# A change to a kernel

A Trainium2 kernel in Tile. Each change is traced through the code before it is run; then its result is given, and at the end why.

## The inputs

From the reference program:

~~~python
kernel_name = 'mk_gnn_ffn_d1_gnn_r8_61dbb5'
~~~

The reference program's inputs, by name, type and shape:

~~~text
x: float32 [1250, 512]
src: int32 [41250]
dst: int32 [41250]
L0_gnn_W1: float32 [128, 512]
L0_gnn_b1: float32 [128]
L0_gnn_W2: float32 [64, 128]
L0_gnn_b2: float32 [64]
L0_gnn_Wd1: float32 [128, 64]
L0_gnn_bd1: float32 [128]
L0_gnn_Wd2: float32 [256, 128]
L0_gnn_bd2: float32 [256]
L0_gnn_Wd3: float32 [512, 256]
L0_gnn_bd3: float32 [512]
L0_ffn_expert_weights: float32 [512, 2]
L0_ffn_expert_indices: int32 [512, 2]
L0_ffn_w1: float32 [8, 512, 256]
L0_ffn_w2: float32 [8, 256, 512]
~~~

## The kernel

This version passes the check below. Parts that the changes do not touch are left out, as marked.

~~~python
from contextlib import ExitStack
import concourse.bass as bass
import concourse.tile as tile
from concourse import mybir
from concourse.masks import make_identity
from concourse._compat import with_exitstack
F32 = mybir.dt.float32
F16 = mybir.dt.float16
BF16 = mybir.dt.bfloat16
U16 = mybir.dt.uint16
I32 = mybir.dt.int32
AF = mybir.ActivationFunctionType
OP = mybir.AluOpType
P = 128
LN_EPS = 1e-5
def kernel_body(tc, *args):
    nc = tc.nc
    with tc.tile_pool(name="flag", bufs=1) as pool:
        flag = pool.tile([1, 1], I32, name="flag")
        earlier = sorted_path(tc, flag, *args)
        missed = nc.values_load(flag[0:1, 0:1], min_val=0, max_val=1)
        with tc.If(missed == 1):
            general_path(tc, earlier, *args)
GN = 6
SL = 256
WIN = 896
GB = 8
SG = 16
LATE = 2
TW = 16
CAP = 160
SHARED = ((0, 1, 2, 3), (4, 5, 6, 7))
LAYER = (4, 6, 8, 10, 12)
# ... lines 34 to 56 left out
):
    nc = tc.nc
    N, D = x.shape
    E = src.shape[0]
    HID = W1T.shape[1]
    LAT = W2T.shape[1]
    D1 = Wd1T.shape[1]
    D2 = Wd2T.shape[1]
    NT = (N + P - 1) // P
    KD = D // P
    K2 = D2 // P
    TOK, TOPK = ew.shape
    TT = TOK // P
    NE, _, FF = w1.shape
    KF = FF // P
    assert HID == P and D1 == P and D == 512 and TOK == 512 and 2 * LAT == P
    NG = (N + GN - 1) // GN
    LASTG = (NG - 1) // SG * SG
    CG = (NG + 1) // 2
    NK = GN * NT
    HT = SL // P
    assert HT == 2 and CG <= P and NT <= TW and GB * NK <= 512
    assert LATE * NT % 4 == 0 and NK % 4 == 0
    def rows(t):
        return min(P, N - t * P)
    NF = N // P
    chunks = [(c, min(512, N - c)) for c in range(0, N, 512)]
    WAHEAD = 3
    MORE = 2
    REST = CAP - P
    ST = NE + len(SHARED)
    share_of = {e: b for b, es in enumerate(SHARED) for e in es}
    assert TOPK == 2 and REST == 32 and KF * CAP <= 512
    assert sorted(share_of) == list(range(NE)) and all(len(es) * REST <= P for es in SHARED)
    ctx.enter_context(tc.manual_schedule())
    const = ctx.enter_context(tc.tile_pool(name="const", bufs=1))
    big = ctx.enter_context(tc.tile_pool(name="big", bufs=1))
    wring = ctx.enter_context(tc.tile_pool(name="wring", bufs=WAHEAD))
    work = ctx.enter_context(tc.tile_pool(name="work", bufs=2))
    dram = ctx.enter_context(tc.tile_pool(name="dram", bufs=1, space=bass.MemoryType.DRAM))
    held = ctx.enter_context(tc.tile_pool(name="held", bufs=len(chunks), space=bass.MemoryType.PSUM))
    graph_only = ctx.enter_context(ExitStack())
    graph = graph_only.enter_context(tc.tile_pool(name="graph", bufs=1))
    ohp = graph_only.enter_context(tc.tile_pool(name="ohp", bufs=3))
    accs = graph_only.enter_context(tc.tile_pool(name="accs", bufs=2, space=bass.MemoryType.PSUM))
    mixed = graph_only.enter_context(tc.tile_pool(name="mixed", bufs=3, space=bass.MemoryType.PSUM))
    def held_bank(name):
        return held.tile([P, 512], F32, tag="held", name=name)
    def bank(name):
        return mixed.tile([P, 512], F32, tag="mixed", name=name)
# ... lines 107 to 109 left out
    win = graph.tile([CG, 2, WIN], I32)
    rest = []
    for c in range(2):
        starts = [min(max(slope * (c * CG + p) - half, 0), last) for p in range(CG)]
        inner = [p for p in range(CG) if 0 < starts[p] < last]
        lo, hi = inner[0], inner[0] + len(inner) // 16 * 16
        cuts = sorted({0, lo, hi, inner[-1] + 1, CG})
        for a, b in zip(cuts[:-1], cuts[1:]):
# ... lines 118 to 127 left out
    for to, of in rest:
        nc.scalar.dma_start(out=to, in_=of)
    xs = big.tile([P, NT, D], F32)
    W1s = const.tile([P, KD, HID], F32)
    SOON = 5
    def load_x(t, q):
        return q.dma_start(out=xs[: rows(t), t, :], in_=x[t * P : t * P + rows(t)]).ins
    for t in range(SOON):
        load_x(t, nc.sync)
        if t == 0:
            nc.sync.dma_start(out=W1s, in_=W1T.rearrange("(k p) f -> p k f", p=P))
    ews = const.tile([P, TT, TOPK], F32)
    eis = const.tile([P, TT, TOPK], I32)
    nc.sync.dma_start(out=eis, in_=ei.rearrange("(t p) k -> p t k", p=P))
    nc.sync.dma_start(out=ews, in_=ew.rearrange("(t p) k -> p t k", p=P))
    gi = const.tile([CG, 2], F32)
# ... lines 144 to 146 left out
    iota_m = const.tile([P, P], F16)
# ... lines 148 to 150 left out
    iota_n = const.tile([P, GN, NT], F16)
# ... lines 152 to 159 left out
    ident = const.tile([P, P], F32)
    make_identity(nc, ident)
    node0 = const.tile([CG, 2], F32)
    nc.vector.tensor_scalar(node0, gi, float(GN), None, op0=OP.mult)
    first = const.tile([CG, 2], F32)
    nc.vector.tensor_scalar(first, gi, float(slope), float(half), op0=OP.mult, op1=OP.subtract)
    nc.vector.tensor_scalar(first, first, 0.0, float(last), op0=OP.max, op1=OP.min)
    lead = const.tile([CG, 2, 2], F32)
    nc.vector.tensor_scalar(lead[:, 0, :], gi, -float(GN), None, op0=OP.mult)
    nc.vector.tensor_scalar(lead[:, 1, :], gi, -float(GN * TW), None, op0=OP.mult)
    ones16 = const.tile([P, 1], F16)
    nc.vector.memset(ones16, 1.0)
    ones = const.tile([P, 1], F32)
    nc.vector.memset(ones, 1.0)
    eps = const.tile([P, 1], F32)
    nc.vector.memset(eps, LN_EPS)
    warm = const.tile([P, 1], F32)
    nc.scalar.activation(warm, eps, AF.Sqrt)
    ident16 = const.tile([P, P], F16)
    nc.vector.tensor_copy(ident16, ident)
    identb = const.tile([P, P], BF16)
    nc.vector.tensor_copy(identb, ident)
    mv = const.tile([P, NT, 2], F32)
    deg = const.tile([P, NT], F32)
    root = const.tile([P, NT], F32)
    dcol = const.tile([P, NT], F32)
    hs = graph.tile([P, NT, HID], F32)
    h2 = graph.tile([P, NT, LAT], F32)
    if NF < NT:
# ... lines 189 to 192 left out
        nc.vector.memset(deg[edge:, NF:], 0.0)
        nc.vector.memset(hs[edge:, NF, :], 0.0)
        nc.vector.memset(h2[edge:, NF, :], 0.0)
    lates = [graph.tile([P, SG, NK], F16, name=f"on1_{i}") for i in range(3)]
    for late in lates:
        nc.vector.memset(late, 0.0)
    iota_d = graph.tile([P, 2, HT * CG, GN], F16)
# ... lines 200 to 205 left out
    less = const.tile([CG, 2], F32)
    begin = const.tile([CG, 2], I32)
    sg = graph.tile([CG, 2, SL], I32)
    dg = graph.tile([CG, 2, SL], I32)
    gathers = []
    winh = win.bitcast(U16).rearrange("p c (w two) -> p c w two", two=2)
    for c in range(2):
        junk = graph.tile([CG, WIN], F16, tag="junk", name=f"junk{c}")
# ... lines 214 to 222 left out
        nc.vector.tensor_scalar(
# ... lines 224 to 227 left out
            op0=OP.add,
            op1=OP.min,
        )
        for a, to in ((dst, dg), (src, sg)):
# ... lines 232 to 239 left out
    for t in range(SOON, NT):
        ins = load_x(t, nc.sync)
        if t == SOON:
            tc.add_manual_dep(
# ... lines 244 to 248 left out
    PER = 512 // HID
    products = [held_bank(f"ph{j}") for j in range((NT + PER - 1) // PER)]
    def statistics(t):
        r = rows(t)
        st = work.tile([P, 6], F32, tag="st", name=f"st{t}")
        nc.vector.bn_stats(st[:r], xs[:r, t, :])
        nc.vector.bn_aggr(mv[:r, t, :], st[:r])
    xTs = {}
    centered = {}
    def center(t):
        r = rows(t)
        centered[t] = work.tile([P, D], F32, tag="xc", name=f"xc{t}")
        nc.scalar.activation(
            centered[t][:r], xs[:r, t, :], AF.Identity, bias=mv[:r, t, 0:1], scale=-1.0
        )
    def turned(t):
        r = rows(t)
        if t not in centered:
            center(t)
        xc = centered.pop(t)
        pt = bank(f"pt{t}").rearrange("p (k r) -> p k r", k=KD)
        for k in range(KD):
            nc.tensor.transpose(pt[:, k, :r], xc[:r, k * P : (k + 1) * P], ident[:r, :r])
        xTs[t] = work.tile([P, KD, P], F32, tag="xT", name=f"xT{t}")
        nc.scalar.copy(xTs[t][:, :, :r], pt[:, :, :r])
    def product(t):
        r = rows(t)
        xT = xTs.pop(t)
        to = products[t // PER][:r, (t % PER) * HID : (t % PER + 1) * HID]
        for k in range(KD):
            nc.tensor.matmul(to, xT[:, k, :r], W1s[:, k, :], start=(k == 0), stop=(k == KD - 1))
    keys_m = graph.tile([P, 2 * CG, HT, 4], F16)
    keys_n = graph.tile([P, 2 * CG, HT, 4], F16)
    keys_d = graph.tile([P, 2, HT * CG, 2], F16)
    def keys(c):
        def new(dt, name):
            return graph.tile([CG, SL], dt, tag=name, name=f"{name}{c}")
        key_d = new(F16, "key_d")
        nc.scalar.activation(key_d, dg[:, c, :], AF.Identity, bias=lead[:, 0, c : c + 1])
        scaled = new(F32, "scaled")
        nc.scalar.activation(
            scaled, dg[:, c, :], AF.Identity, bias=lead[:, 1, c : c + 1], scale=float(TW)
        )
        return key_d, scaled
    def more_keys(c, key_d, scaled):
        def new(dt, name):
            return graph.tile([CG, SL], dt, tag=name, name=f"{name}{c}")
        hi7 = new(I32, "hi7")
        nc.vector.tensor_single_scalar(hi7, sg[:, c, :], 7, op=OP.logical_shift_right)
        key_m = new(F16, "key_m")
        nc.vector.scalar_tensor_tensor(
            key_m, hi7, float(-P), sg[:, c, :], op0=OP.mult, op1=OP.add
        )
        key_n = new(F16, "key_n")
        nc.vector.tensor_tensor(key_n, scaled, hi7, op=OP.add)
        return key_m, key_n, key_d
    def turn_keys(c, key_m, key_n, key_d):
        for key, to, name, copy in (
            (key_m, keys_m, "m", nc.scalar.copy),
            (key_n, keys_n, "n", nc.scalar.copy if c else nc.vector.tensor_copy),
            (key_d, keys_d, "d", nc.scalar.copy),
        ):
            pk = bank(f"pk{name}{c}")
            for h in range(HT):
                nc.tensor.matmul(
                    pk[:, h * CG : (h + 1) * CG],
                    key[:, h * P : (h + 1) * P],
                    ident16[:CG, :CG],
                    start=True,
                    stop=True,
                )
            view = pk[:, : HT * CG]
            if name == "d":
                copy(to[:, c], view.unsqueeze(2).broadcast_to([P, HT * CG, 2]))
            else:
                view = view.rearrange("p (h g) -> p g h", h=HT)
                copy(to[:, c * CG : (c + 1) * CG], view.unsqueeze(3).broadcast_to([P, CG, HT, 4]))
    line = dram.tile([NT * P], F32, name="line")
    drow = big.tile([P, N], F32)
    rrow = win.rearrange("p c w -> p (c w)").bitcast(F32)[0:1, :N]
    ohd = graph.tile([P, HT, 2 * CG, GN], F16)
    def degree_rows(c):
        nc.vector.tensor_tensor(
            ohd[:, :, c * CG : (c + 1) * CG].rearrange("p h g (a f) -> p h g a f", f=2),
            iota_d[:, c].rearrange("p (h g) (a f) -> p h g a f", h=HT, f=2),
            keys_d[:, c]
            .rearrange("p (h g) f -> p h g f", h=HT)
            .unsqueeze(3)
            .broadcast_to([P, HT, CG, GN // 2, 2]),
            op=OP.is_equal,
        )
    nodes = ohd.rearrange("p h g i -> p h (g i)")
    def degree_sums():
        pd = bank("pd")
        for t in range(NT):
# ... lines 344 to 352 left out
        for r, ts in ((P, slice(0, NF)), (rows(NT - 1), slice(NF, NT))):
            nc.scalar.activation(root[:r, ts], pd[:r, ts], AF.Sqrt, bias=ones[:r])
        for r, ts in ((P, slice(0, NF)), (rows(NT - 1), slice(NF, NT))):
            nc.scalar.copy(deg[:r, ts], pd[:r, ts])
    def degree_row():
        for c, w in chunks:
            pr = bank(f"pr{c}")
            for h in range(HT):
                nc.tensor.matmul(
                    pr[0:1, :w], ones16, nodes[:, h, c : c + w], start=(h == 0), stop=(h == HT - 1)
                )
            nc.scalar.activation(rrow[:, c : c + w], pr[0:1, :w], AF.Sqrt, bias=ones[0:1])
    def degree_inverse():
        nc.vector.reciprocal(dcol, root)
        nc.vector.tensor_mul(dcol2, dcol, dcol)
        nc.sync.dma_start(out=line.rearrange("(t p) -> p t", p=P), in_=dcol)
        nc.sync.dma_start(
            out=drow, in_=bass.AP(tensor=line.tensor, offset=line.offset, ap=[[0, P], [1, N]])
        )
    cuts = []
    slot = [0]
    def cut(h, parts, name, later=0):
        r, n = h.shape[0], h.free_size()
        low = work.tile([P, 512], F32, tag="low32", name=f"low{name}")[:r, :n]
        low = low.rearrange("p (a b) -> p a b", b=h.shape[2])
        nc.scalar.copy(parts[0], h)
        def middle():
            nc.vector.tensor_sub(low, h, parts[0])
            nc.scalar.copy(parts[1], low)
            cuts.append((slot[0], lambda: nc.vector.tensor_sub(parts[2], low, parts[1])))
        cuts.append((slot[0] + later, middle))
    def cut_on():
        ready = [c for c in cuts if c[0] < slot[0]][:2]
        for c in ready:
            cuts.remove(c)
            c[1]()
        slot[0] += 1
    hp = [graph.tile([P, NT, HID], BF16, name=f"hp{i}") for i in range(3)]
    scale = const.tile([P, NT], F32)
    dcol2 = const.tile([P, NT], F32)
    sd = const.tile([P, NT], F32)
    def deviations(a, b):
        nc.scalar.activation(sd[:, a:b], mv[:, a:b, 1], AF.Sqrt, bias=eps)
    def scales(a, b):
        nc.vector.reciprocal(scale[:, a:b], sd[:, a:b])
        nc.vector.scalar_tensor_tensor(
            scale[:, a:b], scale[:, a:b], -1.0, dcol[:, a:b], op0=OP.mult, op1=OP.mult
        )
    def scaled_parts(j):
        ts = range(j * PER, min(NT, (j + 1) * PER))
        for t in ts:
            r = rows(t)
            nc.scalar.mul(
                hs[:r, t, :],
                products[j][:r, (t - ts[0]) * HID : (t - ts[0] + 1) * HID],
                scale[:r, t : t + 1],
            )
        s = slice(ts[0], ts[-1] + 1)
        cut(hs[:, s, :], [q[:, s, :] for q in hp], f"h{j}", 1)
    T = big.tile([P, NT, NG * GN], BF16)
    supers = [(g, min(SG, NG - g)) for g in range(0, NG, SG)]
    def onehot(to, iota, key):
        n = iota.shape[1]
        j = key.shape[1]
        nc.vector.tensor_tensor(
            to.rearrange("p j (a f) -> p j a f", f=4),
            iota.rearrange("p (a f) -> p a f", f=4).unsqueeze(1).broadcast_to([P, j, n // 4, 4]),
            key.unsqueeze(2).broadcast_to([P, j, n // 4, 4]),
            op=OP.is_equal,
        )
    def source_rows(g0, ng):
        om = ohp.tile([P, SG * HT, P], F16, tag="om", name=f"om{g0}")
        km = keys_m.rearrange("p g h f -> p (g h) f")
        onehot(om[:, : ng * HT], iota_m, km[:, g0 * HT : (g0 + ng) * HT])
        return om
    def target_rows(g0, ng):
        on0 = ohp.tile([P, SG, NK], F16, tag="on0", name=f"on0_{g0}")
        onehot(on0[:, :ng], iota_n, keys_n[:, g0 : g0 + ng, 0, :])
        on1 = lates[g0 // SG % len(lates)]
        n0 = LATE * NT if g0 < LASTG else 0
        onehot(on1[:, :ng, n0:], iota_n[:, n0:], keys_n[:, g0 : g0 + ng, 1, :])
        return on0, on1
    def count(g0, ng, oh, at):
        om, on0, on1 = oh
        acc = accs.tile([P, 512], F32, tag="acc", name=f"acc{g0}")
# ... lines 438 to 452 left out
        )
    pieces = []
    def fill(n):
        for _ in range(min(n, len(pieces))):
            pieces.pop(0)()
    h1T = graph.tile([P, N], F32)
    h2hm = big.tile([P, NT, 2 * LAT], BF16)
    h2lo = big.tile([P, NT, LAT], BF16)
    def spread(ps, c, w, t, stationaries, start, stop, row0=0):
        r = rows(t)
        lo, hi = max(c, t * P), min(c + w, t * P + r)
        whole = [(s, m, T[:r, t, c : c + w], 0, w) for s, m in stationaries]
        loops = []
# ... lines 466 to 469 left out
        for i, (s, m, moving, a, b) in enumerate(order):
            nc.tensor.matmul(
# ... lines 472 to 474 left out
                start=start and i == 0,
                stop=stop and i == len(order) - 1,
            )
    def first_layer(c, w):
        box = {}
        def part(t):
            if t == 0:
                box["ps"] = bank(f"l1_{c}")
                nc.tensor.matmul(
                    box["ps"][:, :w], b1r, rrow[:, c : c + w], start=True, stop=False
                )
            spread(box["ps"], c, w, t, [(q, HID) for q in hp], False, t == NT - 1)
        def finish():
            nc.scalar.activation(h1T[:, c : c + w], box["ps"][:, :w], AF.Relu)
        def second():
# ... lines 490 to 501 left out
            s = slice(ts[0], ts[-1] + 1)
            cut(h2[:, s, :], [h2hm[:, s, :LAT], h2hm[:, s, LAT:], h2lo[:, s, :]], f"g{c}")
        pieces.extend([lambda t=t: part(t) for t in range(NT)])
        pieces.append(finish)
        pieces.append(second)
    sums = {}
    def second_parts(c, w, ts, thick):
        def part(t):
            if t == 0 and thick:
                sums[c] = held_bank(f"l2_{c}")
            pair = (h2hm, 2 * LAT) if thick else (h2lo, LAT)
            row0 = 0 if thick else t % 2 * LAT
            spread(sums[c], c, w, t, [pair], t == 0 and thick, t == NT - 1 and thick, row0)
        return [lambda t=t: part(t) for t in ts]
    Wd2s = const.tile([P, D2], F32)
    Wd3s = const.tile([P, K2, D], F32)
    bd3s = const.tile([P, D], F32)
    first_w, second_w = {}, {}
    def ring_of(e):
        return wring if e % (WAHEAD + MORE) < WAHEAD else wpost
    def load_first(e):
        if e < NE:
            first_w[e] = ring_of(e).tile([P, KD, FF], F32, tag="w1", name=f"w1_{e}")
            nc.sync.dma_start(out=first_w[e], in_=w1[e].rearrange("(k p) f -> p k f", p=P))
    def load_second(e):
        if e < NE:
            second_w[e] = ring_of(e).tile([P, KF, D], F32, tag="w2", name=f"w2_{e}")
            nc.sync.dma_start(out=second_w[e], in_=w2[e].rearrange("(k p) f -> p k f", p=P))
    def load_expert(e):
        load_first(e)
        load_second(e)
    statistics(0)
    center(0)
    statistics(1)
    center(1)
    first_keys = keys(0)
    turned(0)
    turned(1)
    statistics(2)
    first_keys = more_keys(0, *first_keys)
    turn_keys(0, *first_keys)
    late_keys = keys(1)
    center(2)
    product(0)
    product(1)
    made = {0: (source_rows(*supers[0]),)}
    statistics(3)
    turned(2)
    made[0] = (*made[0], *target_rows(*supers[0]))
    center(3)
    product(2)
    turned(3)
    late_keys = more_keys(1, *late_keys)
    statistics(4)
    W2s = const.tile([P, LAT], F32)
    nc.sync.dma_start(out=W2s, in_=W2T)
    Wd1s = const.tile([P, D1], F32)
    for k in range(2):
        nc.sync.dma_start(out=Wd1s[k * LAT : (k + 1) * LAT, :], in_=Wd1T)
    def column(a, n, name):
        t = const.tile([n, 1], F32, name=name)
        nc.sync.dma_start(out=t, in_=a.rearrange("(p o) -> p o", o=1))
        return t
    b1r = const.tile([1, HID], F32)
# ... lines 566 to 568 left out
    bd2s = [column(bd2[k * P : (k + 1) * P], P, f"bd2s{k}") for k in range(K2)]
    nc.sync.dma_start(out=Wd2s, in_=Wd2T)
    nc.sync.dma_start(out=Wd3s, in_=Wd3T.rearrange("(k p) f -> p k f", p=P))
    nc.sync.dma_start(
        out=bd3s, in_=bass.AP(tensor=bd3.tensor, offset=bd3.offset, ap=[[0, P], [1, D]])
    )
    def weights():
        for e in range(WAHEAD):
            load_expert(e)
    bias1 = const.tile([P, 1], F32)
    def latent_bias():
        pb = bank("pb")
        nc.tensor.matmul(pb[:, 0:1], Wd1s[:LAT], b2s, start=True, stop=True)
        nc.scalar.activation(bias1, pb[:, 0:1], AF.Identity, bias=bd1s)
    steps = "f1 s0 f2 s1 f3 s2 s3 s8 f4 f5 s4 f6 s5 f7 s6 s9 s7"
    BL = TT * TOPK
    LC = 6
    oh = const.tile([P, BL, NE], F16)
    upto = const.tile([P, BL + 1, NE], F16)
    tri = const.tile([P, P], F16)
    every = const.tile([P, P], F16)
    ids = const.tile([P, BL], F32)
    info = const.tile([P, BL, LC], BF16)
    ranks = const.tile([P, BL, NE], F32)
    refused = const.tile([P, BL + TT], F32)
    at_row = graph.tile([P, BL, P], BF16)
    parts = const.tile([P, BL, LC, ST], BF16)
    lists = const.tile([P, LC, ST], F32)
    row = const.tile([P, 1], F32)
    aside = const.tile([P, ST], F32)
    tokens = const.tile([P, ST], I32)
    targets = const.tile([P, ST], I32)
    wslot = const.tile([P, ST], F32)
    pool = nc.gpsimd
    def router_pairs():
        pool.memset(tri, 1.0)
        pool.affine_select(
# ... lines 606 to 608 left out
            compare_op=OP.is_gt,
            fill=0.0,
            base=0,
            channel_multiplier=-1,
# ... lines 613 to 625 left out
        e = const.tile([P, TT, TOPK], F32, name="e")
        diff = const.tile([P, TT], F32, name="diff")
        share = const.tile([P, TT, TOPK], F32, name="share")
        a = const.tile([P, TT], F32, name="wa")
        b = const.tile([P, TT], F32, name="wb")
# ... lines 631 to 636 left out
        def chosen(to, w, op):
            pool.tensor_single_scalar(to, diff, 0.0, op=op)
            pool.tensor_mul(to, to, w)
# ... lines 640 to 643 left out
        total = const.tile([P, TT], F32, name="total")
        twice = const.tile([P, TOPK, TT], F32, name="twice")
# ... lines 646 to 650 left out
        for k in range(TOPK):
            pool.tensor_mul(a, twice[:, k, :], total)
            pool.tensor_add(share[:, :, k], share[:, :, k], a)
            pool.tensor_single_scalar(a, twice[:, 1 - k, :], -float(2 * NE), op=OP.mult)
            pool.tensor_add(pair[:, :, k], pair[:, :, k], a)
        for b in range(BL):
# ... lines 657 to 660 left out
        for i, step in enumerate((1, 2, 4)):
            to = upto[:, 1:] if step == 4 else const.tile([P, BL, NE], F16, name=f"run{i}")
# ... lines 663 to 665 left out
        base = const.tile([P, BL], F32, name="base")
# ... lines 667 to 684 left out
        for i in range(2, 5):
            pool.tensor_copy(info[:, :, i], left)
            if i < 4:
                pool.tensor_sub(left, left, info[:, :, i])
    def router_ranks():
        pr = bank("pr")[:, : BL * NE]
        nc.tensor.matmul(
            pr, every, upto[:, :BL].rearrange("p b e -> p (b e)"), start=True, stop=False
        )
        nc.tensor.matmul(pr, tri, oh.rearrange("p b e -> p (b e)"), start=False, stop=True)
        nc.scalar.copy(ranks, pr.rearrange("p (b e) -> p b e", e=NE))
    def router_places():
# ... lines 697 to 702 left out
        def new(name):
            return const.tile([P, BL], F32, name=name)
        beyond, batch, chunk, at = new("beyond"), new("batch"), new("chunk"), new("at")
        pool.tensor_single_scalar(beyond, rank, float(P), op=OP.is_ge)
        pool.tensor_single_scalar(chunk, ids, -1.0, op=OP.mult)
        pool.tensor_scalar(at, ids, float(REST), -float(P), op0=OP.mult, op1=OP.add)
        for b in range(1, len(SHARED)):
            e0 = SHARED[b][0]
            pool.tensor_single_scalar(batch, ids, float(e0), op=OP.is_ge)
            pool.tensor_add(chunk, chunk, batch)
            pool.tensor_single_scalar(
                batch, batch, float(REST * (SHARED[b - 1][0] - e0)), op=OP.mult
            )
            pool.tensor_add(at, at, batch)
# ... lines 717 to 725 left out
        none = new("none")
        pool.tensor_single_scalar(none, refused[:, :BL], float(ST), op=OP.mult)
        pool.tensor_add(chunk, chunk, none)
        pool.tensor_single_scalar(none[:, :TT], refused[:, BL:], float(2 * ST), op=OP.mult)
        pool.tensor_add(chunks_of[:, :, 1], chunks_of[:, :, 1], none[:, :TT])
        in_chunk = const.tile([P, BL, ST], BF16, name="in_chunk")
# ... lines 732 to 738 left out
        pool.tensor_tensor(
            parts,
            in_chunk.unsqueeze(2).broadcast_to([P, BL, LC, ST]),
            info.unsqueeze(3).broadcast_to([P, BL, LC, ST]),
            op=OP.mult,
        )
    def router_lists():
        pl = bank("pl")
        for b in range(BL):
            nc.tensor.matmul(
                pl[:, : LC * ST],
                at_row[:, b, :],
                parts[:, b].rearrange("p c j -> p (c j)"),
                start=(b == 0),
                stop=(b == BL - 1),
            )
        nc.scalar.copy(lists, pl[:, : LC * ST].rearrange("p (c j) -> p c j", j=ST))
    def router_tokens():
        token, other = lists[:, 0], lists[:, 1]
        pool.tensor_add(token, token, other)
        pool.tensor_single_scalar(tokens, token, float(TOK), op=OP.add)
        pool.tensor_single_scalar(other, token, 0.0, op=OP.is_equal)
        pool.tensor_mul(other, other, aside)
        pool.tensor_add(token, token, lists[:, 5])
        pool.tensor_add(token, token, other)
        pool.tensor_single_scalar(targets, token, float(TOK), op=OP.add)
        pool.tensor_add(wslot, lists[:, 4], lists[:, 3])
        pool.tensor_add(wslot, wslot, lists[:, 2])
    results_d = dram.tile([TOPK * TOK + ST * P, D], F32, name="results_d")
    def clear_results():
        zero = graph.tile([P, D], F32, name="zero")
        nc.vector.memset(zero, 0.0)
        nc.sync.dma_start(
            out=results_d[: TOPK * TOK].rearrange("(t p) d -> p t d", p=P),
            in_=zero.unsqueeze(1).broadcast_to([P, TOPK * TT, D]),
        )
    def both(f, *ts):
        return [lambda t=t: f(t) for t in ts]
    SPLIT = PER * (NT // PER)
    plan = {
        (0, 0): both(product, 3) + [lambda: turn_keys(1, *late_keys)],
        (0, 2): both(statistics, 5),
        (0, 1): both(turned, 4, 5),
        (0, 3): both(statistics, 6) + both(degree_rows, 0, 1),
        (1, 0): both(product, 4) + [degree_sums] + both(turned, 6),
        (1, 2): both(statistics, 7),
        (1, 1): [lambda: deviations(0, SPLIT)] + both(product, 5) + both(turned, 7),
        (1, 3): both(statistics, 8) + [degree_inverse, lambda: scales(0, SPLIT), weights],
        (2, 0): both(product, 6) + both(turned, 8) + both(scaled_parts, 0),
        (2, 2): both(statistics, 9),
        (2, 1): [lambda: deviations(SPLIT, NT)] + both(product, 7) + both(turned, 9),
        (2, 3): [lambda: scales(SPLIT, NT)],
        (3, 0): both(product, 8) + both(scaled_parts, 1),
        (3, 1): both(product, 9) + both(scaled_parts, 2) + [degree_row],
    }
    router_pairs()
    plan[(2, 0)] = plan[(2, 0)] + [router_ranks, router_places]
    plan[(5, 1)] = [latent_bias]
    plan[(5, 3)] = [clear_results]
    plan[(11, 1)] = [router_lists, router_tokens]
    done = 0
    for k, (g0, ng) in enumerate(supers):
        om, on0, on1 = made.pop(k)
        for at in range(0, SG, GB):
            if k + 1 < len(supers):
                if at == 0:
                    ahead = (source_rows(*supers[k + 1]),)
                else:
                    made[k + 1] = (*ahead, *target_rows(*supers[k + 1]))
            if at < ng:
                count(g0 + at, min(GB, ng - at), (om, on0, on1), at)
            for step in plan.get((k, at // GB), ()):
                step()
            cut_on()
            if k >= LAYER[0]:
                fill(3)
            for step in plan.get((k, 2 + at // GB), ()):
                step()
        ready = min(N, (g0 + ng) * GN)
        if k + 1 in LAYER:
            first_layer(done, ready - done)
            done = ready
    c0, c1, c2 = chunks
    def add_last_bias(t):
        r = rows(t)
        nc.vector.tensor_add(xs[:r, t, :], xs[:r, t, :], bd3s[:r])
    for t in range(TT):
        add_last_bias(t)
    begun = done // P
    half = TT + 2
    fill(len(pieces))
    first_layer(done, N - done)
    last = pieces.pop()
    def thick(c, ts):
        return second_parts(*c, ts, thick=True)
    def thin(c, ts):
        return second_parts(*c, ts, thick=False)
    pieces.extend(thick(c0, range(half)) + thin(c0, range(half)))
    pieces.append(last)
    pieces.extend(thick(c0, range(half, begun)) + thin(c0, range(half, begun)))
    pieces.extend(thick(c1, range(begun)))
    while pieces:
        fill(1)
        cut_on()
    while cuts:
        cut_on()
    pieces.extend(thin(c0, range(begun, NT)) + thick(c0, range(begun, NT)))
    fill(len(pieces))
    graph_only.close()
    XG = 5
    YB = 4
    post = ctx.enter_context(tc.tile_pool(name="post", bufs=1, reuse_waits="tile"))
    rings = ctx.enter_context(tc.tile_pool(name="rings", bufs=XG, reuse_waits="tile"))
    ybufs = ctx.enter_context(tc.tile_pool(name="ybufs", bufs=YB, reuse_waits="tile"))
    wpost = ctx.enter_context(tc.tile_pool(name="wpost", bufs=MORE, reuse_waits="tile"))
    psum = ctx.enter_context(
        tc.tile_pool(name="psum", bufs=5, space=bass.MemoryType.PSUM, reuse_waits="tile")
    )
    def bank(name):
        return psum.tile([P, 512], F32, tag="ps", name=name)
    z, y1, y2 = {}, {}, {}
    def latent(c, w):
        z[c] = work.tile([P, 512], F32, tag="z", name=f"z{c}")
        nc.vector.tensor_mul(z[c][:, :w], sums[c][:, :w], drow[:, c : c + w])
    def decode1(c, w):
        p1 = bank(f"pd1_{c}")
        nc.tensor.matmul(p1[:, :w], Wd1s, z[c][:, :w], start=True, stop=True)
        y1[c] = work.tile([P, 512], F32, tag="y1", name=f"y1_{c}")
        nc.scalar.activation(y1[c][:, :w], p1[:, :w], AF.Relu, bias=bias1)
    def decode2(c, w):
        y2[c] = post.tile([P, K2, 512], F32, tag=f"y2_{c}", name=f"y2_{c}")
        for k in range(K2):
            p2 = bank(f"pd2_{c}_{k}")
            nc.tensor.matmul(
                p2[:, :w], Wd2s[:, k * P : (k + 1) * P], y1[c][:, :w], start=True, stop=True
            )
            nc.scalar.activation(y2[c][:, k, :w], p2[:, :w], AF.Relu, bias=bd2s[k])
    def decode3(c, t):
        r = rows(t)
        p3 = bank(f"pd3_{t}")
        for k in range(K2):
            nc.tensor.matmul(
                p3[:r],
                y2[c][:, k, t * P - c : t * P - c + r],
                Wd3s[:, k, :],
                start=(k == 0),
                stop=(k == K2 - 1),
            )
        nc.vector.tensor_add(xs[:r, t, :], p3[:r], xs[:r, t, :])
        if t >= TT:
            q = nc.sync if t < AHEAD else nc.scalar
            q.dma_start(out=out[t * P : t * P + r, :], in_=xs[:r, t, :])
    x2 = post.tile([P, TT, D], F32)
    mv2 = post.tile([P, TT, 2], F32)
    sd2 = post.tile([P, TT], F32)
    rs2 = post.tile([P, TT], F32)
    x2d = dram.tile([TOK + 1, D], F32, name="x2d")
    zeros = post.tile([1, D], F32)
    pool.memset(zeros, 0.0)
    nc.sync.dma_start(out=x2d[TOK : TOK + 1, :], in_=zeros)
    xg = {}
    def second_stats(t):
        st = work.tile([P, 6], F32, tag="st", name=f"st2_{t}")
        nc.vector.bn_stats(st, xs[:, t, :])
        nc.vector.bn_aggr(mv2[:, t, :], st)
        nc.scalar.activation(sd2[:, t : t + 1], mv2[:, t, 1:2], AF.Sqrt, bias=eps)
    def second_norm(t):
        nc.vector.reciprocal(rs2[:, t : t + 1], sd2[:, t : t + 1])
        nc.vector.tensor_scalar(
            x2[:, t, :],
            xs[:, t, :],
            mv2[:, t, 0:1],
            rs2[:, t : t + 1],
            op0=OP.subtract,
            op1=OP.mult,
        )
        nc.sync.dma_start(out=x2d[t * P : (t + 1) * P, :], in_=x2[:, t, :])
    def fetch(j):
        xg[j] = rings.tile([P, D], F32, tag="xg", name=f"xg{j}")
        pool.indirect_dma_start(
            out=xg[j],
            out_offset=None,
            in_=x2d[:],
            in_offset=bass.IndirectOffsetOnAxis(ap=tokens[:, j : j + 1], axis=0),
        )
    xgT = post.tile([P, KD, NE, CAP], F32)
    turns = [0]
    def second_turn(j):
        pt = bank(f"qt{j}").rearrange("p (k r) -> p k r", k=KD)
        for k in range(KD):
            nc.tensor.transpose(pt[:, k, :], xg[j][:, k * P : (k + 1) * P], ident)
        if j < NE:
            to = xgT[:, :, j, :P]
        else:
            es = SHARED[j - NE]
            to = xgT[:, :, es[0] : es[0] + len(es), P:]
            pt = pt[:, :, : len(es) * REST].rearrange("p k (e r) -> p k e r", r=REST)
        (nc.scalar.copy if turns[0] % 2 else nc.vector.tensor_copy)(to, pt)
        turns[0] += 1
    hT = {}
    def hidden(e):
        hT[e] = post.tile([P, KF, CAP], F32, tag=f"hT{e % 5}", name=f"hT{e}")
# ... lines 941 to 951 left out
    def results(j):
        es = (j,) if j < NE else SHARED[j - NE]
        py = bank(f"ey{j}")
# ... lines 955 to 960 left out
        y = ybufs.tile([P, D], F32, tag="y", name=f"y{j}")
        if len(scattered) % 2:
            nc.scalar.mul(y, py, wslot[:, j : j + 1])
        else:
            nc.vector.tensor_scalar(y, py, wslot[:, j : j + 1], None, op0=OP.mult)
        pool.memset(between, 0.0)
        ins = pool.indirect_dma_start(
# ... lines 968 to 976 left out
    between = post.tile([1, 1], F32)
    def add_results(k):
        got = post.tile([P, TT, D], F32, name="got") if k else x2
        for t in range(TT):
            row0 = (k * TT + t) * P
            ins = nc.sync.dma_start(out=got[:, t, :], in_=results_d[row0 : row0 + P]).ins
            for j, ins0 in scattered.items():
                if k == 0 and j == NE - 1:
                    tc.declare_no_dep(ins, ins0, reason="rows of lower experts only")
                else:
                    order(ins, ins0)
        return got
    def order(ins, ins0):
        tc.add_manual_dep(
            ins,
            ins0.name,
            mybir.DependencyInfo(mybir.DependencyClass.Sync, mybir.DependencyReason.DATA),
            reason="rows of results",
        )
    for e in range(WAHEAD, WAHEAD + MORE):
        load_expert(e)
    rest_of_c1 = thin(c1, range(NT)) + thick(c1, range(begun, NT))
    pieces.extend(rest_of_c1)
    pieces.extend(thick(c2, range(NT - 1)) + thin(c2, range(NT)) + thick(c2, range(NT - 1, NT)))
    latent(*c0)
    fill(4)
    decode1(*c0)
    fill(4)
    decode2(*c0)
    fill(4)
    gelu = const.tile([P, 1], F32, name="gelu")
    for t in range(TT):
        decode3(0, t)
        second_stats(t)
        if t:
            second_norm(t - 1)
    second_norm(TT - 1)
    queue = [j for b, es in enumerate(SHARED) for j in (es[0], NE + b, *es[1:])]
    fetched, made_up = list(queue), list(queue)
    for _ in range(XG):
        fetch(fetched.pop(0))
    fill(len(rest_of_c1) - 12)
    latent(*c1)
    fill(len(pieces))
    decode1(*c1)
    latent(*c2)
    decode2(*c1)
    decode1(*c2)
    for t in range(TT, NT):
        add_last_bias(t)
    AHEAD = TT + 2
    decode3(c1[0], TT)
    decode2(*c2)
    nc.scalar.activation(gelu, eps, AF.Gelu)
    for t in range(TT + 1, AHEAD):
        decode3(c1[0], t)
    def turn_next(e):
        need = {e, NE + share_of[e]}
        while need & set(made_up):
            j = made_up.pop(0)
            second_turn(j)
            if fetched:
                fetch(fetched.pop(0))
    turn_next(0)
    covered = const.tile([P, 1], F32, name="covered")
    over = const.tile([P, 1], F32, name="over")
# ... lines 1043 to 1050 left out
    def first(e):
        if e + 1 < NE:
            turn_next(e + 1)
        if e:
            hidden(e)
            load_first(e + WAHEAD + MORE)
    load_first(WAHEAD + MORE)
    for step in steps.split():
        what, j = step[0], int(step[1:])
        if what == "f":
            first(j)
        elif what == "s":
            results(j)
            if j == NE:
                for e in range(WAHEAD + MORE, NE):
                    load_second(e)
    assert steps.endswith(f"s{NE - 1}")
    got = [add_results(k) for k in range(TOPK)]
    for t in range(AHEAD, NT):
        decode3(c1[0] if t < 2 * TT else c2[0], t)
    for t in range(TT):
        nc.vector.tensor_add(xs[:, t, :], xs[:, t, :], got[0][:, t, :])
    for t in range(TT):
        nc.vector.tensor_add(xs[:, t, :], xs[:, t, :], got[1][:, t, :])
        nc.sync.dma_start(out=out[t * P : (t + 1) * P, :], in_=xs[:, t, :])
    return []
@with_exitstack
# ... lines 1078 to 1099 left out
):
    nc = tc.nc
    def store(out, in_):
        ins = nc.sync.dma_start(out=out, in_=in_).ins
        for ins0 in earlier:
            tc.add_manual_dep(
                ins,
                ins0.name,
                mybir.DependencyInfo(mybir.DependencyClass.Sync, mybir.DependencyReason.DATA),
                reason="rows of the output",
            )
    N, D = x.shape
    E = src.shape[0]
    HID = W1T.shape[1]
    LAT = W2T.shape[1]
    D1 = Wd1T.shape[1]
    D2 = Wd2T.shape[1]
    NT = (N + P - 1) // P
    NPAD = NT * P
    KD = D // P
    K2 = D2 // P
    TOK, TOPK = ew.shape
    TT = TOK // P
    NE, _, FF = w1.shape
    KF = FF // P
    assert HID == P and D1 == P and D == 512 and TOK == 512
    def rows(t):
        return min(P, N - t * P)
    chunks = [(c, min(512, N - c)) for c in range(0, N, 512)]
    NB = 3
    WB = (N + NB - 1) // NB
    blocks = [(b * WB, min(WB, N - b * WB)) for b in range(NB)]
    WAHEAD = 3
    const = ctx.enter_context(tc.tile_pool(name="gconst", bufs=1))
    big = ctx.enter_context(tc.tile_pool(name="gbig", bufs=1))
    wring = ctx.enter_context(tc.tile_pool(name="gwring", bufs=WAHEAD))
    ohp = ctx.enter_context(tc.tile_pool(name="gohp", bufs=2))
    work = ctx.enter_context(tc.tile_pool(name="gwork", bufs=2))
    psum = ctx.enter_context(tc.tile_pool(name="gpsum", bufs=8, space=bass.MemoryType.PSUM))
    def bank(name):
        return psum.tile([P, 512], F32, tag="ps", name=name)
    EC = (E + P - 1) // P
# ... lines 1142 to 1144 left out
    edges_i = const.tile([P, 2, EC], I32)
# ... lines 1146 to 1158 left out
    iota = const.tile([P, NPAD], F16)
# ... lines 1160 to 1162 left out
    ident = const.tile([P, P], F32)
    make_identity(nc, ident)
    ones = const.tile([P, P], F32)
    nc.vector.memset(ones, 1.0)
    eps = const.tile([P, 1], F32)
    nc.vector.memset(eps, LN_EPS)
    edges = const.tile([P, 2, EC], F32)
    nc.vector.tensor_copy(edges, edges_i)
    xs = big.tile([P, NT, D], F32)
    NF = N // P
    nc.sync.dma_start(out=xs[:, :NF, :], in_=x[: NF * P].rearrange("(t p) d -> p t d", p=P))
    if NF < NT:
        nc.sync.dma_start(out=xs[: rows(NF), NF, :], in_=x[NF * P :])
    W1s = const.tile([P, KD, HID], F32)
    nc.scalar.dma_start(out=W1s, in_=W1T.rearrange("(k p) f -> p k f", p=P))
    W2s = const.tile([P, LAT], F32)
    nc.scalar.dma_start(out=W2s, in_=W2T)
    Wd1s = const.tile([LAT, D1], F32)
    nc.scalar.dma_start(out=Wd1s, in_=Wd1T)
    Wd2s = const.tile([P, D2], F32)
    nc.scalar.dma_start(out=Wd2s, in_=Wd2T)
    Wd3s = const.tile([P, K2, D], F32)
    nc.scalar.dma_start(out=Wd3s, in_=Wd3T.rearrange("(k p) f -> p k f", p=P))
    def column(a, n, name):
        t = const.tile([n, 1], F32, name=name)
        nc.scalar.dma_start(out=t, in_=a.rearrange("(p o) -> p o", o=1))
        return t
# ... lines 1190 to 1193 left out
    bd3s = const.tile([P, D], F32)
    nc.scalar.dma_start(
        out=bd3s, in_=bass.AP(tensor=bd3.tensor, offset=bd3.offset, ap=[[0, P], [1, D]])
    )
    ews = const.tile([P, TT, TOPK], F32)
    nc.scalar.dma_start(out=ews, in_=ew.rearrange("(t p) k -> p t k", p=P))
    eis = const.tile([P, TT, TOPK], I32)
    nc.scalar.dma_start(out=eis, in_=ei.rearrange("(t p) k -> p t k", p=P))
    expert_w = {}
    def load_expert(e):
        if e < NE:
            a = wring.tile([P, KD, FF], F32, tag="w1", name=f"w1_{e}")
            nc.sync.dma_start(out=a, in_=w1[e].rearrange("(k p) f -> p k f", p=P))
            b = wring.tile([P, KF, D], F32, tag="w2", name=f"w2_{e}")
            nc.sync.dma_start(out=b, in_=w2[e].rearrange("(k p) f -> p k f", p=P))
            expert_w[e] = (a, b)
    for e in range(WAHEAD):
        load_expert(e)
    def normalised(t, r, name):
        st = work.tile([P, 6], F32, tag="st", name=f"{name}st{t}")
        nc.vector.bn_stats(st[:r], xs[:r, t, :])
        mv = work.tile([P, 2], F32, tag="mv", name=f"{name}mv{t}")
        nc.vector.bn_aggr(mv[:r], st[:r])
        sd = work.tile([P, 1], F32, tag="sd", name=f"{name}sd{t}")
        nc.scalar.activation(sd[:r], mv[:r, 1:2], AF.Sqrt, bias=eps[:r])
        rs = work.tile([P, 1], F32, tag="rs", name=f"{name}rs{t}")
        nc.vector.reciprocal(rs[:r], sd[:r])
        xn = work.tile([P, D], F32, tag="xn", name=f"{name}xn{t}")
        nc.vector.tensor_scalar(
            xn[:r], xs[:r, t, :], mv[:r, 0:1], rs[:r], op0=OP.subtract, op1=OP.mult
        )
        return xn
    def transposed(xn, r, to, name):
        pt = bank(name).rearrange("p (k r) -> p k r", k=KD)
        for k in range(KD):
            nc.tensor.transpose(pt[:, k, :r], xn[:r, k * P : (k + 1) * P], ident[:r, :r])
        nc.scalar.copy(to, pt[:, :, :r])
    hs = big.tile([P, NT, HID], F32)
    def first_product(t):
        r = rows(t)
        xn = normalised(t, r, "a")
        xT = work.tile([P, KD, P], F32, tag="xT", name=f"xT{t}")
        transposed(xn, r, xT[:, :, :r], f"pt{t}")
        ph = bank(f"ph{t}")
        for k in range(KD):
            nc.tensor.matmul(
                ph[:r, :HID], xT[:, k, :r], W1s[:, k, :], start=(k == 0), stop=(k == KD - 1)
            )
        nc.scalar.copy(hs[:r, t, :], ph[:r, :HID])
        nc.gpsimd.tensor_add(xs[:r, t, :], xs[:r, t, :], bd3s[:r])
    for t in range(NT):
        first_product(t)
    T = big.tile([P, NT, N], F32)
    nc.vector.memset(T, 0.0)
    with tc.For_i(0, EC, 1) as j:
        ohs = ohp.tile([P, NPAD], F16, name="ohs")
        nc.vector.tensor_scalar(ohs, iota, edges[:, 0, bass.ds(j, 1)], None, op0=OP.is_equal)
        ohd = ohp.tile([P, NPAD], F16, name="ohd")
# ... lines 1252 to 1259 left out
    degp = big.tile([P, NPAD], F32)
# ... lines 1261 to 1269 left out
    def inverse_root(to, ps, name):
        n = to.shape[1]
        sq = work.tile([P, 512], F32, tag="sq", name=name)
        nc.scalar.activation(sq[:, :n], ps[:, :n], AF.Sqrt)
        nc.vector.reciprocal(to, sq[:, :n])
    dcol = const.tile([P, NT], F32)
# ... lines 1276 to 1281 left out
    drow = big.tile([P, N], F32)
# ... lines 1283 to 1286 left out
    def spread(h, m, c, w, name):
        ps = bank(name)
        for t in range(NT):
            r = rows(t)
            nc.tensor.matmul(
                ps[:m, :w], h[:r, t, :m], T[:r, t, c : c + w], start=(t == 0), stop=(t == NT - 1)
            )
        u = work.tile([P, 512], F32, tag="u", name=f"u{name}")
        nc.vector.tensor_mul(u[:m, :w], ps[:m, :w], drow[:m, c : c + w])
        return u
    for t in range(NT):
        r = rows(t)
        nc.vector.tensor_scalar(hs[:r, t, :], hs[:r, t, :], dcol[:r, t : t + 1], None, op0=OP.mult)
    h1T = big.tile([P, N], F32)
    h2 = big.tile([P, NT, LAT], F32)
    for c, w in chunks:
        u = spread(hs, HID, c, w, f"l1_{c}")
        nc.scalar.activation(h1T[:, c : c + w], u[:, :w], AF.Relu, bias=b1s)
        for t in range(c // P, (c + w + P - 1) // P):
            r = rows(t)
# ... lines 1307 to 1310 left out
            nc.vector.tensor_scalar(
                h2[:r, t, :], p2[:r, :LAT], dcol[:r, t : t + 1], None, op0=OP.mult
            )
    eif = const.tile([P, TT * TOPK], F32)
    nc.vector.tensor_copy(eif, eis.rearrange("p t k -> p (t k)"))
    cw = const.tile([P, NE, TT], F32)
    for e in range(NE):
        m = work.tile([P, TT, TOPK], F32, tag="cm", name=f"cm{e}")
        nc.vector.scalar_tensor_tensor(
# ... lines 1320 to 1323 left out
            op0=OP.is_equal,
            op1=OP.mult,
        )
        nc.vector.tensor_reduce(cw[:, e, :], m, mybir.AxisListType.X, OP.add)
    def decode(c, w):
        u = spread(h2, LAT, c, w, f"l2_{c}")
        zT = work.tile([LAT, 512], F32, tag="zT", name=f"zT{c}")
        nc.scalar.activation(zT[:, :w], u[:LAT, :w], AF.Identity, bias=b2s)
        p1 = bank(f"pd1_{c}")
        nc.tensor.matmul(p1[:, :w], Wd1s, zT[:, :w], start=True, stop=True)
        y1 = work.tile([P, 512], F32, tag="y1", name=f"y1_{c}")
        nc.scalar.activation(y1[:, :w], p1[:, :w], AF.Relu, bias=bd1s)
        y2 = work.tile([P, K2, 512], F32, tag="y2", name=f"y2_{c}")
        for k in range(K2):
# ... lines 1338 to 1340 left out
            )
            nc.scalar.activation(y2[:, k, :w], p2[:, :w], AF.Relu, bias=bd2s[k])
        for t in range(c // P, (c + w + P - 1) // P):
            r = rows(t)
            p3 = bank(f"pd3_{t}")
            for k in range(K2):
# ... lines 1347 to 1352 left out
                )
            nc.vector.tensor_add(xs[:r, t, :], p3[:r], xs[:r, t, :])
            if t >= TT:
                store(out[t * P : t * P + r, :], xs[:r, t, :])
    x2T = big.tile([P, KD, TOK], F32)
    def second_norm():
        for t in range(TT):
            xn = normalised(t, P, "b")
            transposed(xn, P, x2T[:, :, t * P : (t + 1) * P], f"qt{t}")
    def expert(e):
        hT = work.tile([P, KF, TOK], F32, tag="hT", name=f"hT{e}")
# ... lines 1364 to 1375 left out
    def combine(e, hT):
        for t in range(TT):
# ... lines 1378 to 1386 left out
            nc.vector.scalar_tensor_tensor(
                xs[:, t, :], py, cw[:, e, t : t + 1], xs[:, t, :], op0=OP.mult, op1=OP.add
            )
            if e == NE - 1:
                store(out[t * P : (t + 1) * P, :], xs[:, t, :])
    decode(*chunks[0])
    second_norm()
# ... lines 1394 to 1401 left out
_TRANSPOSED = {"L0_gnn_W1", "L0_gnn_W2", "L0_gnn_Wd1", "L0_gnn_Wd2", "L0_gnn_Wd3"}
_INS = [
# ... lines 1404 to 1408 left out
def kernel(**inputs):
# ... lines 1410 to 1416 left out
    for name in _INS:
# ... lines 1418 to 1420 left out
        args.append(
            nc.dram_tensor(f"in_{name}_dram", a.shape, _mybir.dt.from_np(a.dtype), kind="ExternalInput").ap()
        )
    shape = _np.shape(inputs["x"])
    args.append(nc.dram_tensor("out_dram", shape, _mybir.dt.float32, kind="ExternalOutput").ap())
# ... lines 1426 to 1430 left out
~~~

## The check

Each version is built for the chip and then run in the instruction-level simulator with its race detector on. The run must end, and the outputs must be finite and agree with the reference within bounds. A version can fail by a data race, a semaphore race, a deadlock, NaN or inf, wrong values, a read of memory that it has not written, or a refusal by the build. The simulator fills memory that was never written with NaN and refuses most reads of bytes that still belong to an earlier tile. Tile gives a tile its slot at its first write; tiles of one tag take their slots in the order in which the code first writes them, while other ready work may be reordered; a deadlock over slots is found when the kernel is built.

## Change 1, to the kernel above

~~~diff
--- before.py
+++ after.py
@@ -408,7 +408,7 @@
                 scale[:r, t : t + 1],
             )
         s = slice(ts[0], ts[-1] + 1)
-        cut(hs[:, s, :], [q[:, s, :] for q in hp], f"h{j}", 1)
+        cut(hs[:, s, :], [q[:, s, :] for q in hp], f"h{j}", j == 0)
     T = big.tile([P, NT, NG * GN], BF16)
     supers = [(g, min(SG, NG - g)) for g in range(0, NG, SG)]
     def onehot(to, iota, key):
@@ -580,7 +580,7 @@
         pb = bank("pb")
         nc.tensor.matmul(pb[:, 0:1], Wd1s[:LAT], b2s, start=True, stop=True)
         nc.scalar.activation(bias1, pb[:, 0:1], AF.Identity, bias=bd1s)
-    steps = "f1 s0 f2 s1 f3 s2 s3 s8 f4 f5 s4 f6 s5 f7 s6 s9 s7"
+    steps = "f1 s0 f2 s1 f3 s2 s3 s8 f4 f5 f6 f7 s9 s4 s5 s6 s7"
     BL = TT * TOPK
     LC = 6
     oh = const.tile([P, BL, NE], F16)
@@ -774,28 +774,39 @@
         )
     def both(f, *ts):
         return [lambda t=t: f(t) for t in ts]
-    SPLIT = PER * (NT // PER)
+    groups = [(a, min(NT, a + PER)) for a in range(0, NT, PER)]
     plan = {
-        (0, 0): both(product, 3) + [lambda: turn_keys(1, *late_keys)],
+        (0, 0): both(product, 3) + [lambda: turn_keys(1, *late_keys)] + both(center, 4),
         (0, 2): both(statistics, 5),
-        (0, 1): both(turned, 4, 5),
+        (0, 1): both(turned, 4) + both(center, 5),
         (0, 3): both(statistics, 6) + both(degree_rows, 0, 1),
-        (1, 0): both(product, 4) + [degree_sums] + both(turned, 6),
+        (1, 0): both(turned, 5)
+        + both(product, 4)
+        + [degree_sums, lambda: deviations(*groups[0])]
+        + both(center, 6),
         (1, 2): both(statistics, 7),
-        (1, 1): [lambda: deviations(0, SPLIT)] + both(product, 5) + both(turned, 7),
-        (1, 3): both(statistics, 8) + [degree_inverse, lambda: scales(0, SPLIT), weights],
-        (2, 0): both(product, 6) + both(turned, 8) + both(scaled_parts, 0),
+        (1, 1): both(turned, 6) + both(product, 5) + both(center, 7),
+        (1, 3): both(statistics, 8) + [degree_inverse, lambda: scales(*groups[0]), weights],
+        (2, 0): both(turned, 7)
+        + both(product, 6)
+        + both(scaled_parts, 0)
+        + [lambda: deviations(*groups[1])]
+        + both(center, 8),
         (2, 2): both(statistics, 9),
-        (2, 1): [lambda: deviations(SPLIT, NT)] + both(product, 7) + both(turned, 9),
-        (2, 3): [lambda: scales(SPLIT, NT)],
-        (3, 0): both(product, 8) + both(scaled_parts, 1),
-        (3, 1): both(product, 9) + both(scaled_parts, 2) + [degree_row],
+        (2, 1): both(turned, 8) + both(product, 7) + both(center, 9),
+        (2, 3): [lambda: scales(*groups[1])],
+        (3, 0): both(turned, 9)
+        + both(product, 8)
+        + [lambda: deviations(*groups[2])]
+        + both(scaled_parts, 1)
+        + [router_ranks, router_places],
+        (3, 1): both(product, 9) + [degree_row],
+        (3, 3): [lambda: scales(*groups[2])],
+        (4, 0): both(scaled_parts, 2),
     }
     router_pairs()
-    plan[(2, 0)] = plan[(2, 0)] + [router_ranks, router_places]
     plan[(5, 1)] = [latent_bias]
     plan[(5, 3)] = [clear_results]
-    plan[(11, 1)] = [router_lists, router_tokens]
     done = 0
     for k, (g0, ng) in enumerate(supers):
         om, on0, on1 = made.pop(k)
@@ -821,8 +832,8 @@
     c0, c1, c2 = chunks
     def add_last_bias(t):
         r = rows(t)
-        nc.vector.tensor_add(xs[:r, t, :], xs[:r, t, :], bd3s[:r])
-    for t in range(TT):
+        pool.tensor_add(xs[:r, t, :], xs[:r, t, :], bd3s[:r])
+    for t in range(NT):
         add_last_bias(t)
     begun = done // P
     half = TT + 2
@@ -838,8 +849,11 @@
     pieces.extend(thick(c0, range(half, begun)) + thin(c0, range(half, begun)))
     pieces.extend(thick(c1, range(begun)))
     while pieces:
+        if len(pieces) == begun:
+            router_lists()
         fill(1)
         cut_on()
+    router_tokens()
     while cuts:
         cut_on()
     pieces.extend(thin(c0, range(begun, NT)) + thick(c0, range(begun, NT)))
@@ -892,6 +906,7 @@
     mv2 = post.tile([P, TT, 2], F32)
     sd2 = post.tile([P, TT], F32)
     rs2 = post.tile([P, TT], F32)
+    shift2 = post.tile([P, TT], F32)
     x2d = dram.tile([TOK + 1, D], F32, name="x2d")
     zeros = post.tile([1, D], F32)
     pool.memset(zeros, 0.0)
@@ -904,13 +919,20 @@
         nc.scalar.activation(sd2[:, t : t + 1], mv2[:, t, 1:2], AF.Sqrt, bias=eps)
     def second_norm(t):
         nc.vector.reciprocal(rs2[:, t : t + 1], sd2[:, t : t + 1])
-        nc.vector.tensor_scalar(
+        nc.vector.scalar_tensor_tensor(
+            shift2[:, t : t + 1],
+            mv2[:, t, 0:1],
+            -1.0,
+            rs2[:, t : t + 1],
+            op0=OP.mult,
+            op1=OP.mult,
+        )
+        nc.scalar.activation(
             x2[:, t, :],
             xs[:, t, :],
-            mv2[:, t, 0:1],
-            rs2[:, t : t + 1],
-            op0=OP.subtract,
-            op1=OP.mult,
+            AF.Identity,
+            bias=shift2[:, t : t + 1],
+            scale=rs2[:, t : t + 1],
         )
         nc.sync.dma_start(out=x2d[t * P : (t + 1) * P, :], in_=x2[:, t, :])
     def fetch(j):
@@ -1003,7 +1025,8 @@
     decode1(*c0)
     fill(4)
     decode2(*c0)
-    fill(4)
+    fill(len(rest_of_c1) - 8)
+    latent(*c1)
     gelu = const.tile([P, 1], F32, name="gelu")
     for t in range(TT):
         decode3(0, t)
@@ -1015,15 +1038,11 @@
     fetched, made_up = list(queue), list(queue)
     for _ in range(XG):
         fetch(fetched.pop(0))
-    fill(len(rest_of_c1) - 12)
-    latent(*c1)
+    decode1(*c1)
     fill(len(pieces))
-    decode1(*c1)
     latent(*c2)
     decode2(*c1)
     decode1(*c2)
-    for t in range(TT, NT):
-        add_last_bias(t)
     AHEAD = TT + 2
     decode3(c1[0], TT)
     decode2(*c2)
~~~

### Trace

1. The hunks, in order.
 - `cut(..., j == 0)`: delay of the split of `hs` into `hp`; tag `low32` (2 slots).
 - `steps`: order of `hidden` and `results`; tags `hT0..hT4`, `w1`, `w2`, `y`, and DRAM `results_d`.
 - `plan`: `center`, `turned`, `product`, `deviations`, `scales`, `scaled_parts`, router steps; tags `xc`, `xT`, `low32`, mixed banks.
 - `add_last_bias`: moves to Pool, now for all t in one place; `xs`, `bd3s`.
 - `router_lists` moves into the `while pieces` drain loop and `router_tokens` right behind that loop; bank `pl`, `lists`, `tokens`.
 - New `shift2`; `second_norm` writes `x2` on ScalarE.
 - Tail fills, `latent(*c1)`, `decode1(*c1)` move; held banks, tags `z`, `y1`.

2. Sizes. The plan names tiles up to 9 and three chunks exist, so NT=10 and N lies in 1153..1280. PER=4 gives `groups` = (0,4), (4,8), (8,10). Each super k has two passes: plan (k,0), `cut_on`, `fill`, plan (k,2), then (k,1), `cut_on`, `fill`, (k,3).

3. Does each `center(t)` follow `statistics(t)`? statistics(4) precedes the loop and center(4) is in (0,0). For 5: (0,2) then (0,1), which runs later. For 6: (0,3) then (1,0). For 7: (1,2) then (1,1). For 8: (1,3) then (2,0). For 9: (2,2) then (2,1). All are in order.

4. Can the two `xc` slots block in a manual schedule? Order: c4, t4, c5, t5, c6, t6, c7, t7, c8, t8, c9, t9. At most one centered tile is outstanding at each new write. `if t not in centered` finds each one present, so nothing is centered twice. Closed.

5. `xT` with 2 slots: turned3, product3, turned4, turned5, product4, turned6, product5, turned7, product6, turned8, product7, turned9, product8, product9. turned6 takes the slot of xT4, whose last reader product4 was issued in (1,0). turned9 takes the slot of xT7, read by product7 in (2,1). No wait points forward.

6. Scales. deviations(0,4) in (1,0) reads `mv` of tiles 0..3. deviations(4,8) in (2,0) needs statistics 7, from (1,2). deviations(8,10) in (3,0) needs statistics 9, from (2,2). scales follow at (1,3), (2,3), (3,3); the first comes after `degree_inverse` in the same list, so `dcol` exists. scaled_parts(0) at (2,0) reads products 0..3; (1) at (3,0) reads products 4..7, with product 7 at (2,1); (2) at (4,0) reads products 8, 9, issued at (3,0) and (3,1). Every `scale` column is written first.

7. Is `hp` complete before `first_layer` reads it? Slot count before `cut_on` is 2k + pass.
 - Group 0 is queued at slot 4 with key 5 (`True` adds one). At slot 6 middle0 runs and queues last0 with key 6.
 - Group 1 is queued at slot 6 with key 6. At slot 7 the ready list is middle1 and last0; both run. last1 gets key 7 and runs at slot 8.
 - Group 2 is queued at (4,0), slot 8, key 8. middle2 runs at slot 9, last2 at slot 10, which is (5,0).
 - Pieces appear at the end of k=3 and `fill(3)` starts at k=4: parts 0,1,2 at slot 8; 3,4,5 at slot 9; 6,7,8 at slot 10; then part 9.
 Part 4 follows last1. Part 8 is issued at slot 10 after `cut_on()` issued last2. This is a margin of zero slots, but the order is right. `rrow` is still filled by `degree_row` in (3,1).

8. `low32`: low2 is first written by middle2 at slot 9 and takes low0's slot, whose last reader last0 ran at slot 7. Closed.

9. Router. `router_ranks` and `router_places` in (3,0) come after `router_pairs()`, before any `l1` bank is held. `router_places` and `router_pairs` are partly left out; what is printed has Pool working on const tiles. `router_lists` reads `at_row` (graph pool) and `parts`, both before `graph_only.close()`.

10. Does `len(pieces) == begun` occur exactly once? The last entry of LAYER is 12, so k=11 sets done = 192*6 = 1152, and begun = 9. The list ends with `thick(c1, range(begun))`, nine pieces, preceded by others, and shrinks by one per trip. The test fires at 9, once. `finish` and `second` have been issued by then, so no `l1` bank is held; `pl` is written and copied at once. The open sums of c0 are in held banks, so its start flag clears nothing of theirs: the zero region is one bank, per the Trainium skill's PSUM page. `lists` then precedes `router_tokens`, and `tokens` precedes `fetch`.

11. `pool.tensor_add` on `xs`: both inputs and the output are SBUF fp32, which Pool may touch. All three operands start at partition 0. The removed later loop covered t in TT..NT, so each tile is biased once. Readers of raw `xs` (statistics, center) were all issued by (2,2) and (2,1). `decode3` adds after it across engines, a dependency Tile tracks.

12. `shift2` = -mean * rs, written by VectorE after the reciprocal of the same column. A VectorE read of a value just written by VectorE is not safe by program order (the Trainium skill's VectorE page), but these are tracked tiles and Tile emits the wait. ACTIVATE computes func(scale*in+bias), with `[128,1]` pointers allowed, so `x2` = rs*x - mean*rs: the same value as before up to rounding. `sd2` and `mv2` are written in `second_stats(t)` first. `shift2` adds 16 bytes per partition of data; the total cannot be formed.

13. Tail. `rest_of_c1` has 10 thin and 1 thick pieces, 11 in all. The fills are 4 + 4 + (11-8) = 11, so `sums[c1]` is finished exactly when `latent(*c1)` reads it, and no c2 piece has begun. `z[c2]` takes the slot of `z[c0]`, read by decode1(c0). `y1[c2]` takes that of `y1[c0]`, read by decode2(c0). `latent(*c2)` follows `fill(len(pieces))`. The held ring has three slots for sums c0, c1, c2, with the product banks last read by (4,0).

14. `steps`. `hT5`, `hT6`, `hT7` take the tags of `hT0`, `hT1`, `hT2`; their readers are s0, s1, s2 and s8, all before f4. `hT4` has its own tag. s9 needs `hT4..hT7`, written by f4..f7 just before it, and s4..s7 read them afterwards; no later `hidden` overwrites them. w1_5, w1_6, w1_7 are loaded after hidden 0, 1, 2 as before, hidden(0) being in lines not printed. `load_second(5..7)` follows s8, before s9 reads them; w2_0..w2_2 have their last reader in s8.

15. `results_d`: the k=0 load drops its order only against j=7. Scatters 9, 4, 5, 6 still get `order`, and the string still ends in s7. The body of `results` is partly left out; the set of keys in `scattered` that `add_results` goes through does not depend on the position of s9. Expert 7 is the highest, so its rows belong to k=1, as the reason string says. Eight `hT` reads and ten `y` tiles through 4 slots keep each scatter next to its own write, so no slot wait points forward.

16. Weighing. No fault was found. The riskiest new access is part 8 reading `hp[2]` of group 2 in (5,0), closed by `cut_on()` standing before `fill(3)` in the same pass. Next is `latent(*c1)`, closed by the count 4+4+3 = 11. What remains is the SBUF total and the unprinted parts of `results` and the router. The forecast is a pass.

Verdict before the run: it passes the check (chance of passing: 87 in 100).

### Result

The version passed the check. It also gave the right result on a Trainium2 chip.

## Why change 1 passed

A near version read memory that it had not written, or went out of bounds:

~~~text
RuntimeError: Attempt to read data for sbuf tensor hp2_201 (id: 48) accessed memory that's uninitialized
~~~

From that version to this one:

~~~diff
--- before.py
+++ after.py
@@ -796,10 +796,12 @@
         (2, 1): both(turned, 8) + both(product, 7) + both(center, 9),
         (2, 3): [lambda: scales(*groups[1])],
-        (3, 0): both(turned, 9) + both(product, 8) + [router_ranks, router_places],
-        (3, 1): both(product, 9)
+        (3, 0): both(turned, 9)
+        + both(product, 8)
+        + [lambda: deviations(*groups[2])]
         + both(scaled_parts, 1)
-        + [lambda: deviations(*groups[2]), degree_row],
-        (4, 2): [lambda: scales(*groups[2])],
-        (4, 1): both(scaled_parts, 2),
+        + [router_ranks, router_places],
+        (3, 1): both(product, 9) + [degree_row],
+        (3, 3): [lambda: scales(*groups[2])],
+        (4, 0): both(scaled_parts, 2),
     }
     router_pairs()
~~~

`fill(3)` starts at k=4 on the pieces queued at the end of k=3, so `part(8)` is issued in the first pass of k=5, where `slot[0]` is 10. It reads all three `hp` tiles for tile 8. `scaled_parts(2)` in `(4, 0)` queues its cut at slot 8. `c[0] < slot[0]` lets `middle` run at slot 9, and the step writing `parts[2]` runs at slot 10. `cut_on()` stands before `fill(3)`, so that write is issued first, with no slot to spare.

The near version had `scaled_parts(2)` in `(4, 1)`, slot 9. Its `middle` runs at slot 10 and the `parts[2]` write at slot 11, while `part(8)` still reads at slot 10. `hp[0]` and `hp[1]` are written by then, and only `hp[2]` is not, which agrees with the message on `hp2_201`. The message does not name the reader; `part(8)` is likely.

The rule comes from the code (the `cut_on` and `fill` counters) and from the message: Tile orders a read after a write already issued and cannot supply a later one. The scales also had to move earlier, since `scaled_parts(2)` reads them; `(3, 3)` comes after `deviations(*groups[2])` in `(3, 0)`.

The trace in hindsight. The forecast was right, and step 7 decided it: the recount gives slot 10 for both the last `hp[2]` write and `part(8)`, write first. Step 15 says "Eight `hT` reads"; by `es = (j,) if j < NE else SHARED[j - NE]` each of the eight tiles serves its own result and one shared result, so there are sixteen uses. The slot argument does not depend on it. Steps 9, 14 and 15 rested partly on left-out lines of the router, `hidden` and `results`. The pass settles the SBUF total and, for this run, the unprinted router and result lines; the chip run gave right values too.

To carry over. When a plan moves a producer whose later parts are issued by a deferred queue, count the slot of the last deferred write and the slot of the first piece that reads it, including which call comes first within that slot.
